# A change to a kernel

A Trainium2 kernel in raw Bass. Each change is traced through the code before it is run; then its result is given, and at the end why.

## The inputs

From the reference program:

~~~python
kernel_name = 'mk_sandwich_d2_jaxref_r8_8b0e7a'
~~~

The reference program's inputs, by name, type and shape:

~~~text
L0_attn_hidden_states: float32 [8, 256, 128]
L0_attn_Wq: float32 [128, 128]
L0_attn_bq: float32 [128]
L0_attn_Wqa: float32 [128, 16]
L0_attn_bqa: float32 [16]
L0_attn_Wk: float32 [128, 128]
L0_attn_bk: float32 [128]
L0_attn_Wka: float32 [128, 16]
L0_attn_bka: float32 [16]
L0_attn_Wt: float32 [128, 128]
L0_attn_bt: float32 [128]
L0_ffn_Wqkv: float32 [6, 128, 3072]
L0_ffn_q_scale: float32 [6, 64]
L0_ffn_k_scale: float32 [6, 64]
L0_ffn_Wo: float32 [6, 1024, 128]
L0_ffn_ln_g: float32 [6, 128]
L0_ffn_ln_b: float32 [6, 128]
L0_ffn_W1: float32 [6, 128, 682]
L0_ffn_b1: float32 [6, 682]
L0_ffn_W2: float32 [6, 341, 128]
L0_ffn_b2: float32 [6, 128]
L1_attn_W_left: float32 [256, 128]
L1_attn_conv_w: float32 [256, 1, 4]
L1_attn_conv_b: float32 [256]
L1_attn_W_delta: float32 [256, 256]
L1_attn_b_delta: float32 [256]
L1_attn_W_B: float32 [16, 256]
L1_attn_W_C: float32 [16, 256]
L1_attn_A_log: float32 [16]
L1_attn_W_right: float32 [256, 128]
L1_attn_ln_g: float32 [256]
L1_attn_ln_b: float32 [256]
L1_attn_W_out: float32 [128, 256]
L1_ffn_gate_w: float32 [128, 8]
L1_ffn_w1: float32 [8, 128, 512]
L1_ffn_w2: float32 [8, 512, 128]
~~~

## The kernel

This version passes the check below. Parts that the changes do not touch are left out, as marked.

~~~python
from contextlib import ExitStack
import numpy as np
import concourse.bass as bass
from concourse import mybir
F32 = mybir.dt.float32
ALU = mybir.AluOpType
ACT = mybir.ActivationFunctionType
AX = mybir.AxisListType
B, S, C = 8, 256, 128
T = B * S
CH = 512
NCH = T // CH
H0, DH0 = 16, 8
DEPTH, HEADS, DH, WIN = 6, 16, 64, 32
INNER = HEADS * DH
NP = HEADS // 2
UNIT = 512
NU = T // UNIT
# ... lines 19 to 26 left out
def view(buf, col, *pattern, p0=0, rows=128):
    a = buf[p0:p0 + rows, 0:1]
    return bass.AP(a.tensor, a.offset + col, [[a.ap[0][0], rows]] + [list(x) for x in pattern])
# ... lines 30 to 44 left out
    def sb(self, name, cols, rows=128):
        return self.mem.enter_context(self.nc.sbuf_tensor(name, [rows, cols], F32))
# ... lines 47 to 51 left out
class Norm:
# ... lines 53 to 70 left out
    def root(self, act, bank, eps, c):
        act.wait_ge(self.var, self.n + c + 1)
        act.activation(self.q[:, self.cols(c)], bank[:, :], ACT.Ln, bias=eps).then_inc(self.rs0, 1)
        act.wait_ge(self.rs0, self.n + c + 1)
        act.activation(self.q[:, self.cols(c)], self.q[:, self.cols(c)], ACT.Exp, scale=-0.5).then_inc(self.rs, 1)
    def scale(self, dve, dst, c):
        dve.wait_ge(self.cen, self.n + c + 1)
        dve.wait_ge(self.rs, self.n + c + 1)
        dve.tensor_tensor(dst[:, self.cols(c)], self.c[:, self.cols(c)], self.q[:, self.cols(c)], ALU.mult).then_inc(self.out, 1)
# ... lines 80 to 95 left out
    def vector_scale(self, dve, dst, add_to=None, added=None):
        for c in range(NCH):
            if add_to is not None and c:
                self.add(dve, dst, add_to, added, c - 1)
            self.scale(dve, dst, c)
# ... lines 101 to 106 left out
def additive_attention(nc, io, x, con):
    scale = 1.0 / float(np.sqrt(DH0))
    with Pool(nc) as m:
# ... lines 110 to 116 left out
        sb = m.sb("a_sb", 2, rows=H0)
        rc, raw = m.sb("a_rcp", B), m.sb("a_raw", B)
        prod = m.sb("a_prod", T)
        pool_q, pool_k = m.sb("a_poolq", B), m.sb("a_poolk", B)
        bank = m.banks("a_bank")
# ... lines 122 to 161 left out
        def _(act):
# ... lines 163 to 171 left out
            for turn in range(2):
                for b in range(B):
                    if b % 2 == 0:
                        act.wait_ge(s_low, turn * NCH + b // 2 + 2)
                    act.activation(w[:, b * S:b * S + S], bank[b // 2][0:H0, (b % 2) * S:(b % 2) * S + S], ACT.Exp,
                                   scale=scale, bias=low[:, b:b + 1], accum_out=sm[:, b:b + 1]).then_inc(s_exp, 1)
            for b in range(B):
                if b % 2 == 0:
                    act.wait_ge(s_pooled, NCH + b // 2 + 1)
                act.activation(h[:, b * S:(b + 1) * S], q[:, b * S:(b + 1) * S], ACT.Copy,
                               scale=pool_k[:, b:b + 1]).then_inc(s_wv, 1)
            n2.scalar(act, bank, con.eps)
        @block.vector
        def _(dve):
# ... lines 186 to 188 left out
            dve.tensor_scalar(sb[:, :], sbias[:, :], scale, None, ALU.mult).then_inc(s_low, 1)
            dve.wait_ge(s_low, 1)
            for turn, (src, pooled) in enumerate(((q, pool_q), (k, pool_k))):
                for c in range(NCH):
# ... lines 193 to 196 left out
                    dve.tensor_scalar(mx[:, two], mx[:, two], sbias[:, turn:turn + 1], -scale, ALU.add,
                                      ALU.mult).then_inc(s_max, 1)
                    dve.wait_ge(s_max, 2 * n + 2)
                    dve.tensor_scalar(low[:, two], mx[:, two], sb[:, turn:turn + 1], None, ALU.add).then_inc(s_low, 1)
                for c in range(NCH):
# ... lines 202 to 206 left out
                    dve.tensor_tensor(prod[:, a], bank[4 + c][:, :], src[:, a], ALU.mult).then_inc(s_prod, 1)
                    dve.wait_ge(s_prod, 3 * n + 2)
                    dve.tensor_reduce(raw[:, two], view(prod, c * CH, [S, 2], [1, S]), AX.X, ALU.add).then_inc(s_prod, 1)
                    dve.wait_ge(s_prod, 3 * n + 3)
                    dve.tensor_tensor(pooled[:, two], raw[:, two], rc[:, two], ALU.mult).then_inc(s_pooled, 1)
                    dve.wait_ge(s_pooled, n + 1)
                    if turn == 0:
                        dve.wait_ge(s_k, c + 1)
                        for b in (2 * c, 2 * c + 1):
                            dve.tensor_scalar(k[:, b * S:(b + 1) * S], k[:, b * S:(b + 1) * S], pool_q[:, b:b + 1],
                                              None, ALU.mult).then_inc(s_mqk, 1)
# ... lines 218 to 221 left out
                                         in1=q[:, c * CH:(c + 1) * CH], op0=ALU.add, op1=ALU.add).then_inc(s_y, 1)
            dve.wait_ge(s_y, NCH)
            n2.vector_centre(dve, bank, prod)
            n2.vector_scale(dve, h, x, s_x)
def need(eng, sem, value):
    if not isinstance(value, int) or value > 0:
        eng.wait_ge(sem, value)
def local_attention(nc, io, x, con):
    NI = DEPTH * NU
    LAST = NI - 1
    with Pool(nc) as m:
        YB = S + 1
        y = m.sb("y_t", B * YB)
        flat = m.sb("f_flat", T)
        ps = m.mem.enter_context(nc.psum_tensor("f_ps", [128, 8 * CH], F32))
        wq, wk, wv, wo = (m.sb(f"f_{n}", INNER) for n in ("wq", "wk", "wv", "wo"))
        w1, w2 = m.sb("f_w1", 2 * DI), m.sb("f_w2", 3 * C)
        cols = m.sb("f_cols", DEPTH * 13)
        fcol = m.sb("f_fcol", 9)
        base_c, base_s = m.sb("f_basec", 2 * S), m.sb("f_bases", 2 * S)
        tab_c, tab_s = m.sb("f_tabc", 2 * S), m.sb("f_tabs", 2 * S)
        same_head, ident = m.sb("f_same", C), m.sb("f_ident", C)
        mask, halves = m.sb("f_mask", 4 * 64), m.sb("f_halves", 2)
        maskb = m.mem.enter_context(nc.sbuf_tensor("f_maskb", [128, 4 * 64], mybir.dt.bfloat16))
        identb = m.mem.enter_context(nc.sbuf_tensor("f_identb", [128, C], mybir.dt.bfloat16))
        v = m.sb("f_v", 8 * CH)
        raw, sq, shuf = (m.sb(f"f_{n}", 2 * UNIT) for n in ("raw", "sq", "shuf"))
        rot = [m.sb(f"f_rot{b}", 2 * UNIT) for b in range(2)]
        rn = m.sb("f_rn", 4 * UNIT)
        KOFF = UNIT + WIN
        qk = [m.sb(f"f_qk{b}", KOFF + UNIT) for b in range(2)]
        s = [m.sb(f"f_s{b}", UNIT) for b in range(2)]
        mx, sm, rc = m.sb("f_max", 8), m.sb("f_sum", 8), m.sb("f_rcp", 8)
        ptz = m.sb("f_ptz", 8 * 96)
        o = m.sb("f_o", NP * UNIT)
        cen, sq2, xn = (m.sb(f"f_{n}", UNIT) for n in ("cen", "sq2", "xn"))
        gate, hid = m.sb("f_gate", 3 * UNIT), m.sb("f_hid", 3 * UNIT)
        sem = {n: m.sem("f_" + n) for n in (
            "const wv0 wv1 wqk0 wqk1 wo w1 w2 zero flat v_mm v a_mm raw sq n_mm ln rn shuf turned straight rot qk s_mm max "
            "shift exp sum rcp p t_mm ptz pv_mm o wo_mm y1 mean cen sq2 var ln2 rs2 scaled xn g_mm gelu h_mm hid "
            "w2_mm y2 fcol tab seen cross").split()}
        bank = lambda k, n=1: view(ps, k * CH, *([[CH, n]] if n > 1 else []), [1, CH])
        pair_of = lambda buf, col, p0=0, rows=128: view(buf, col, [S, 2], [1, S], p0=p0, rows=rows)
        shifted = lambda u: view(y, 2 * u * YB, [YB, 2], [1, S])
        tokens = lambda u, g: view(y, 2 * u * YB + g, [YB, 2], [1, S], p0=64 * g, rows=64)
        Y0, H0_, G0 = NU, 1, 1
        GBANK = (2, 0, 1)
        n2_out = o[:, T:2 * T]
        n2_bank = [bank(4 + c) for c in range(NCH)]
        added = m.sem("f_added")
        ended = lambda c: NI - NU + c + 1 + Y0
        def iterations(eng, slot, behind):
            for j in range(5, 8):
                slot(-1, NU - 1, j, False, True, False)
            for j in range(8):
                slot(0, 0, j, True, True, False)
            with eng.Fori(0, DEPTH - 1) as turn:
                for c in range(1, NU + 1):
                    for j in range(8):
                        slot(turn * NU + c, c % NU, j, True, True, True)
            for i in range(NI - NU + 1, LAST):
                for j in range(8):
                    slot(i, i % NU, j, True, True, True)
            for j in range(8):
                slot(LAST, NU - 1, j, True, False, True)
            for j in range(8):
                slot(NI, 0, j, False, False, True)
                behind(j)
        consts = [(cols[:, :], io["f_cols"]), (base_c[:, :], io["k_cos"]), (base_s[:, :], io["k_sin"]),
                  (same_head[:, :], io["k_same"]), (ident[:, :], io["k_ident"]), (mask[:, :], io["k_mask"]),
                  (halves[:, :], io["k_halves"])]
        n_const = 16 * len(consts)
        NL = NU * NP
        def load_in(sp, r, k):
            half = slice(k * CH, k * CH + CH)
            sp.dma_start(wq[:, half], io["f_wq"][r][:, half]).then_inc(sem[f"wqk{k}"], 16)
            sp.dma_start(wk[:, half], io["f_wk"][r][:, half]).then_inc(sem[f"wqk{k}"], 16)
            sp.dma_start(wv[:, half], io["f_wv"][r][:, half]).then_inc(sem[f"wv{k}"], 16)
        def load_out(sp, r):
            sp.dma_start(wo[:, :], io["f_wo"][r]).then_inc(sem["wo"], 16)
        def load_ffn(sp, r):
            sp.dma_start(w1[:, :], io["f_w1"][r]).then_inc(sem["w1"], 16)
            sp.dma_start(w2[:, :], io["f_w2"][r]).then_inc(sem["w2"], 16)
        def half_of(buf, g):
            a = buf[g:g + 1, 0:1]
            return bass.AP(a.tensor, a.offset, [[2 * a.ap[0][0], 64], [1, 2 * UNIT]])
        def swap(sp, n):
            need(sp, sem["raw"], n + 1)
            need(sp, sem["rot"], n)
            for g in range(2):
                sp.dma_start(half_of(shuf, g), half_of(raw, 1 - g)).then_inc(sem["shuf"], 16)
        def cross(sp, n):
            need(sp, sem["rn"], n + 1)
            need(sp, sem["qk"], n)
            for g in range(2):
                sp.dma_start(view(rn, S, [UNIT, 2], [1, S], p0=64 * g, rows=64),
                             view(rn, 2 * UNIT, [UNIT, 2], [1, S], p0=64 - 64 * g, rows=64)).then_inc(sem["cross"], 16)
        def layer(sp, r, first, more):
            for n in range(NL):
                swap(sp, r * NL + n)
                cross(sp, r * NL + n)
                if not first and n == 6:
                    need(sp, sem["wo_mm"], r * NU)
                    load_out(sp, r)
                if not first and n == 11:
                    need(sp, sem["h_mm"], r * NU * 3)
                    need(sp, sem["w2_mm"], r * NU)
                    load_ffn(sp, r)
                for k in range(2):
                    if more and n == NL - 5 + 4 * k:
                        need(sp, sem["a_mm"], r * NL + n + 1)
                        need(sp, sem["v_mm"], r * NL + n + 1)
                        load_in(sp, r + 1, k)
        n1 = Norm(m, con, "f_ln1", (o, o[:, T:2 * T]))
        n1_banks = [bank(k) for k in range(8)]
        n2 = Norm(m, con, "f_ln2", (v, v[:, T:2 * T]))
        body = ExitStack()
        block = body.enter_context(nc.Block())
        @block.sync
        def _(sp):
            load(sp, sem["const"], consts)
            load_in(sp, 0, 0)
            load_in(sp, 0, 1)
            load_out(sp, 0)
            load_ffn(sp, 0)
            layer(sp, 0, True, True)
            with sp.Fori(1, DEPTH - 1) as r:
                layer(sp, r, False, True)
            layer(sp, DEPTH - 1, False, False)
        @block.tensor
        def _(pe):
            def gather(sm_, value):
                if not isinstance(value, int) or value > 0:
                    pe.wait_ge(sm_, value)
                    pe.sem_inc(sem["seen"], 1)
            def values(i, m, q):
                need(pe, sem["y2"], i - NU + 1 + Y0)
                need(pe, sem[f"wv{q // 4}"], (i // NU) * 16 + 16)
                need(pe, sem["v"], i * 8 + q)
                if q == 0:
                    need(pe, sem["gelu"], i * 3 - 6 + 1 + G0)
                for b in range(2):
                    at = (2 * m + b) * YB + 64 * (q % 4)
                    mm = pe.matmul(view(ps, 2 * CH, [1, CH], p0=64 * b, rows=64), y[:, at:at + 64],
                                   wv[:, CH * (q // 4):CH * (q // 4) + CH], start=True, stop=True)
                mm.then_inc(sem["v_mm"], 1)
            def project(i, m, j):
                need(pe, sem["y2"], i - NU + 1 + Y0)
                need(pe, sem[f"wqk{j // 4}"], (i // NU) * 32 + 32)
                if j == 0:
                    need(pe, sem["gelu"], i * 3 - 6 + 3 + G0)
                need(pe, sem["ln"], i * 8 + j)
                pe.matmul(pair_of(ps, 0), wq[:, 128 * j:128 * j + 128], shifted(m), start=True, stop=True)
                pe.matmul(pair_of(ps, CH), wk[:, 128 * j:128 * j + 128], shifted(m), start=True,
# ... lines 376 to 381 stand in the diff
                            to = 64 * h if b == 0 else 64 - 64 * h
                            mm = pe.matmul(view(ps, CH * b + S * t, [1, S], p0=to, rows=64),
                                           same_head[64 * h:64 * h + 64, 64 * h:64 * h + 64],
                                           sq[64 * h:64 * h + 64, UNIT * t + S * b:UNIT * t + S * b + S], start=True, stop=True)
                mm.then_inc(sem["n_mm"], 1)
            def scores(i, j):
                gather(sem["qk"], i * 8 + j + 1)
                gather(sem["p"], i * 8 + j)
                if isinstance(i, int) and i + j == 0:
                    pe.wait_ge(sem["zero"], 2)
                    pe.sem_inc(sem["seen"], 1)
                t = qk[j % 2]
                for h in range(2):
                    pe.matmul(view(ps, (4 + h) * CH, [1, 256]), identb[:, :], maskb[:, :], start=True, stop=False,
                              skip_group_check=True)
                for w in range(UNIT // WIN):
                    for h in range(2):
                        keys = (view(t, KOFF + WIN * w, [-WIN, 2], [1, WIN], p0=64 * h, rows=64) if w % 2 == 0
                                else view(t, KOFF + WIN * (w - 1), [1, 2 * WIN], p0=64 * h, rows=64))
                        four, b = w // 4 % 2, w // 8
                        mm = pe.matmul(view(ps, (4 + h) * CH + (2 * four + b) * 64, [1, 64], p0=WIN * (w % 4), rows=WIN),
                                       t[64 * h:64 * h + 64, WIN * w:WIN * w + WIN], keys, start=False, stop=True,
                                       skip_group_check=True)
                mm.then_inc(sem["s_mm"], 1)
            def turn(i, j):
# ... lines 407 to 412 left out
            def mix(i, j):
                gather(sem["ptz"], i * 8 + j + 1)
                gather(sem["o"], i * 8 + j)
                if j % 4 == 0:
                    gather(sem["v"], i * 8 + j + 4)
                for p in range(4):
                    n = 96 if p < 3 else 64
                    for h in range(2):
                        for b in range(2):
                            mm = pe.matmul(view(ps, (6 + b) * CH + S * b + 64 * p, [1, n], p0=64 * h, rows=64),
# ... lines 423 to 426 left out
            def wo_part(i, lo, hi):
                need(pe, sem["o"], i * 8 + hi)
                if lo == 0:
                    need(pe, sem["wo"], (i // NU) * 16 + 16)
                    need(pe, sem["y2"], i + Y0)
                for j in range(lo, hi):
                    mm = pe.matmul(bank(3), wo[:, 128 * j:128 * j + 128], o[:, UNIT * j:UNIT * j + UNIT],
# ... lines 434 to 442 left out
            def gate_mm(i, f):
                if f == 0:
                    need(pe, sem["xn"], i + 1)
                    need(pe, sem["w1"], (i // NU) * 16 + 16)
# ... lines 447 to 455 left out
            def w2_mm(i):
                need(pe, sem["w2"], (i // NU) * 16 + 16)
                need(pe, sem["hid"], i * 3 + 3 + H0_)
                for f, (f0, n) in enumerate(FB):
                    mm = pe.matmul(bank(3), w2[0:n, f * C:f * C + C], hid[0:n, f * UNIT:f * UNIT + UNIT],
                                   start=(f == 0), stop=(f == 2))
                mm.then_inc(sem["w2_mm"], 1)
            def slot(i, m, j, run, more, before):
                k = i - 1
                has, u, a = (run, i, j + 2) if j < 6 else (more, i + 1, j - 6)
                had1, u1, b1 = (run, i, j - 1) if j >= 1 else (before, k, 7)
                had2, u2, b2 = (run, i, j - 2) if j >= 2 else (before, k, j + 6)
                mu, mk = (m if j < 6 else (m + 1) % NU), (m - 1) % NU
                if run:
                    scores(i, j)
                if before and j == 6:
                    need(pe, sem["ln"], i * 8 + 8 if run else 0)
# ... lines 473 to 476 left out
                if has:
# ... lines 478 to 492 left out
                if before and j == 7:
                    w2_mm(k)
                if has:
                    norms(u, a)
                if had1:
                    turn(u1, b1)
                if before and j == 5:
                    if run:
# ... lines 501 to 503 left out
                if before and j == 6:
                    hid_mm(k, 2)
            n1.tensor(pe, con.ones, n1_banks, x)
            pe.wait_ge(sem["const"], n_const)
            pe.wait_ge(sem["zero"], 1)
            pe.wait_ge(n1.out, n1.n + NCH)
            def behind(j):
                if j == 6:
                    n2.var_mm(pe, con.ones, n2_bank[0], 0)
                if j == 7:
                    n2.var_mm(pe, con.ones, n2_bank[1], 1)
                for c in {2: range(3), 7: range(3, 4)}.get(j, ()):
                    pe.wait_ge(sem["flat"], c + 1)
                    n2.mean_mm(pe, con.ones, n2_bank[c], flat, c)
                if j == 7:
                    n2.var_mm(pe, con.ones, n2_bank[2], 2)
                    n2.var_mm(pe, con.ones, n2_bank[3], 3)
            iterations(pe, slot, behind)
        @block.scalar
        def _(act):
            def value_copy(i, q):
                need(act, sem["v_mm"], i * 8 + q + 1)
                if q % 4 == 0:
                    need(act, sem["pv_mm"], i * 8 - 4 + q)
                act.activation(view(v, INNER * (q % 4) + CH * (q // 4), [1, CH]), bank(2), ACT.Copy).then_inc(sem["v"], 1)
# ... lines 529 to 535 stand in the diff
                act.activation(sq[:, :], raw[:, :], ACT.Square).then_inc(sem["sq"], 1)
            def inverse_norm(i, j):
                need(act, sem["n_mm"], i * 8 + j + 1)
                need(act, sem["qk"], i * 8 + j)
                act.activation(view(rn, 0, [UNIT, 4], [1, S]), view(ps, 0, [S, 4], [1, S]), ACT.Ln, scale=float(2.0 ** 20)).then_inc(sem["ln"], 1)
                need(act, sem["ln"], i * 8 + j + 1)
                act.activation(view(rn, 0, [UNIT, 4], [1, S]), view(rn, 0, [UNIT, 4], [1, S]), ACT.Exp, scale=-0.5,
                               bias=con.lift).then_inc(sem["rn"], 1)
            def spread(i, j):
                need(act, sem["t_mm"], i * 8 + j + 1)
                need(act, sem["pv_mm"], i * 8 + j)
                act.activation(view(ptz, 32, [96, 8], [1, 32]), view(ps, 6 * CH + 32, [64, 8], [1, 32]), ACT.Copy)
                act.activation(view(ptz, 0, [96, 8], [1, 32]), view(ps, 6 * CH, [64, 8], [1, 32]), ACT.Copy,
                               scale=halves[:, 0:1])
                act.activation(view(ptz, 64, [96, 7], [1, 32]), view(ps, 6 * CH + 64, [64, 7], [1, 32]), ACT.Copy,
                               scale=halves[:, 1:2]).then_inc(sem["ptz"], 1)
            def out_copy(i, j):
                need(act, sem["pv_mm"], i * 8 + j + 1)
                if j == 0:
                    need(act, sem["wo_mm"], i)
                act.activation(view(o, UNIT * j, [S, 2], [1, S]), view(ps, 6 * CH, [CH + S, 2], [1, S]),
                               ACT.Copy).then_inc(sem["o"], 1)
            def gelu(i, f):
                n = FB[f][1]
                need(act, sem["g_mm"], i * 3 + f + 1)
                act.activation(gate[0:n, f * UNIT:f * UNIT + UNIT], view(ps, GBANK[f] * CH, [1, CH], rows=n),
                               ACT.Gelu, bias=fcol[0:n, 5 + f:6 + f]).then_inc(sem["gelu"], 1)
            def slot(i, m, j, run, more, before):
                k = i - 1
                has, u, a = (run, i, j + 2) if j < 6 else (more, i + 1, j - 6)
                had1, u1, b1 = (run, i, j - 1) if j >= 1 else (before, k, 7)
                had2, u2, b2 = (run, i, j - 2) if j >= 2 else (before, k, j + 6)
                if j == 0 and m == 1:
                    nc.scalar.preload_act_table_set(ACT_SET)
                if before and j == 6:
# ... lines 571 to 576 left out
                if run:
                    need(act, sem["shift"], i * 8 + j + 1)
                    act.activation(view(ps, 4 * CH, [CH, 2], [1, S]), view(s[j % 2], 0, [S, 2], [1, S]),
                                   ACT.Exp, scale=8.0).then_inc(sem["exp"], 1)
                if had2 and j == 6:
                    out_copy(u2, b2)
                if has:
# ... lines 584 to 586 left out
                if has:
                    value_copy(u, a)
                if before and j == 4:
                    need(act, sem["var"], k + 1)
                    act.activation(sq2[:, :], bank(3), ACT.Ln, bias=con.eps).then_inc(sem["ln2"], 1)
                    need(act, sem["ln2"], k + 1)
                    act.activation(bank(3), sq2[:, :], ACT.Exp, scale=-0.5).then_inc(sem["rs2"], 1)
                if before and j == 5:
                    need(act, sem["scaled"], k + 1)
                    act.activation(xn[:, :], xn[:, :], ACT.Identity, scale=fcol[:, 0:1], bias=fcol[:, 1:2]).then_inc(sem["xn"], 1)
                if has:
                    inverse_norm(u, a)
                if had1:
                    spread(u1, b1)
                if before and j == 5:
                    gelu(k, 0)
            nc.scalar.preload_act_table_set(ACT_SET)
            n1.scalar(act, n1_banks, con.eps)
            act.wait_ge(sem["const"], n_const)
            def behind(j):
                if j == 5:
                    for c in range(3):
                        n2.square(act, c)
                if j == 6:
                    n2.root(act, n2_bank[0], con.eps, 0)
                if j == 7:
                    n2.root(act, n2_bank[1], con.eps, 1)
                    n2.square(act, 3)
                    n2.root(act, n2_bank[2], con.eps, 2)
                    n2.root(act, n2_bank[3], con.eps, 3)
# ... lines 617 to 636 stand in the diff
            def tables(i):
                need(dve, sem["straight"], i * 8)
                need(dve, sem["turned"], i * 8)
                for k in range(2):
                    for tab, base, n in ((tab_c, base_c, 0), (tab_s, base_s, 1)):
# ... lines 642 to 652 stand in the diff
                need(dve, sem["cross"], (i * 8 + j + 1) * 32)
                dve.scalar_tensor_tensor(out=view(qk[j % 2], 0, [KOFF, 2], [1, UNIT]), in0=view(rn, 0, [UNIT, 2], [1, UNIT]),
                                         scalar=1e12, in1=view(rot[j % 2], 0, [UNIT, 2], [1, UNIT]),
                                         op0=ALU.min, op1=ALU.mult).then_inc(sem["qk"], 1)
            def soft_a(i, j):
                t = s[j % 2]
                need(dve, sem["s_mm"], i * 8 + j + 1)
                dve.tensor_reduce(view(mx, 0, [4, 2], [1, 4]), view(ps, 4 * CH, [CH, 2], [64, 4], [1, 64]), AX.X,
                                  ALU.max).then_inc(sem["max"], 1)
                need(dve, sem["max"], i * 8 + j + 1)
                need(dve, sem["t_mm"], i * 8 + j - 1)
                dve.tensor_tensor(view(t, 0, [S, 2], [64, 4], [1, 64]), view(ps, 4 * CH, [CH, 2], [64, 4], [1, 64]),
                                  view(mx, 0, [4, 2], [1, 4], [0, 64]), ALU.subtract).then_inc(sem["shift"], 1)
            def soft_b(i, j):
                t = s[j % 2]
                need(dve, sem["exp"], i * 8 + j + 1)
                dve.tensor_reduce(view(sm, 0, [4, 2], [1, 4]), view(ps, 4 * CH, [CH, 2], [64, 4], [1, 64]), AX.X,
                                  ALU.add).then_inc(sem["sum"], 1)
                need(dve, sem["sum"], i * 8 + j + 1)
                dve.reciprocal(rc[:, :], sm[:, :]).then_inc(sem["rcp"], 1)
                need(dve, sem["rcp"], i * 8 + j + 1)
                dve.tensor_tensor(view(t, 0, [S, 2], [64, 4], [1, 64]), view(ps, 4 * CH, [CH, 2], [64, 4], [1, 64]),
                                  view(rc, 0, [4, 2], [1, 4], [0, 64]), ALU.mult).then_inc(sem["p"], 1)
            def hidden(i, f):
                n = FB[f][1]
                need(dve, sem["h_mm"], i * 3 + f + 1)
                need(dve, sem["gelu"], i * 3 + f + 1 + G0)
                dve.scalar_tensor_tensor(out=hid[0:n, f * UNIT:f * UNIT + UNIT], in0=view(ps, 3 * CH, [1, CH], rows=n),
                                         scalar=fcol[0:n, 2 + f:3 + f], in1=gate[0:n, f * UNIT:f * UNIT + UNIT],
                                         op0=ALU.add, op1=ALU.mult).then_inc(sem["hid"], 1)
            def slot(i, m, j, run, more, before):
                k = i - 1
                has, u, a = (run, i, j + 2) if j < 6 else (more, i + 1, j - 6)
                next1, u1, a1 = (run, i, j + 1) if j < 7 else (more, i + 1, 0)
                mk = (m - 1) % NU
                if run:
                    soft_a(i, j)
                if before and j == 6:
# ... lines 691 to 702 stand in the diff
                    need(dve, sem["wo_mm"], k + 1)
                    for g in range(2):
                        ins = dve.tensor_tensor(tokens(mk, g), tokens(mk, g), pair_of(ps, 3 * CH, 64 * g, 64), ALU.add)
                    ins.then_inc(sem["y1"], 1)
                if before and j == 3:
                    need(dve, sem["gelu"], k * 3 + G0)
                    dve.tensor_scalar(fcol[:, :], cols[:, bass.ds((k // NU) * 13 + 4, 9)], 1.0, None, ALU.mult).then_inc(sem["fcol"], 1)
# ... lines 710 to 717 stand in the diff
                    dve.tensor_tensor(xn[:, :], cen[:, :], bank(3), ALU.mult).then_inc(sem["scaled"], 1)
                if before and j == 7:
                    need(dve, sem["w2_mm"], k + 1)
                    for g in range(2):
                        ins = dve.scalar_tensor_tensor(out=tokens(mk, g), in0=pair_of(ps, 3 * CH, 64 * g, 64),
                                                       scalar=fcol[64 * g:64 * g + 64, 8:9], in1=tokens(mk, g),
                                                       op0=ALU.add, op1=ALU.add)
                    ins.then_inc(sem["y2"], 1)
            dve.sem_inc(sem["y2"], Y0)
            dve.sem_inc(sem["hid"], H0_)
            dve.sem_inc(sem["gelu"], G0)
            dve.memset(view(y, 0, [YB, B], [1, 1], p0=64, rows=64), 0.0)
            for t in qk:
                mm = dve.memset(t[:, UNIT:KOFF], 0.0)
            mm.then_inc(sem["zero"], 1)
            n1.vector_centre(dve, n1_banks, x)
            for c in range(NCH):
                dve.wait_ge(n1.cen, n1.n + c + 1)
                dve.wait_ge(n1.rs, n1.n + c + 1)
                for g in range(2):
                    ins = dve.tensor_tensor(tokens(c, g), pair_of(n1.c, c * CH, 64 * g, 64),
                                            pair_of(n1.q, c * CH, 64 * g, 64), ALU.mult)
                ins.then_inc(n1.out, 1)
            dve.wait_ge(n1.out, n1.n + NCH)
            dve.wait_ge(sem["zero"], 1)
# ... lines 743 to 745 left out
            def behind(j):
                for c in {1: range(3), 7: range(3, 4)}.get(j, ()):
                    dve.wait_ge(sem["y2"], ended(c))
                    for g in range(2):
                        ins = dve.tensor_scalar(pair_of(flat, c * CH, 64 * g, 64), tokens(c, g), 1.0, None, ALU.mult)
# ... lines 751 to 754 left out
                for c in range(NCH if j == 7 else 0):
                    n2.scale(dve, n2_out, c)
# ... lines 757 to 759 left out
def state_space(nc, io, x, con):
    BF16 = mybir.dt.bfloat16
    K = DN // 128
    with Pool(nc) as m:
        ps = m.mem.enter_context(nc.psum_tensor("s_ps", [128, 8 * CH], F32))
# ... lines 765 to 778 left out
        bank = lambda k, n=1, rows=128: view(ps, k * CH, [1, n * CH], rows=rows)
        sem = {n: m.sem("s_" + n) for n in (
            "load pick left_mm left conv xl right_mm gate dpre_mm dpre dabs dexp dlog bc_mm bc split "
            "a_in a0 a1 a2 zero dx fin b_mm c_mm c_in decay drive scan prod acc gated mean cen sq var lv rstd nrm aff o_mm o").split()}
# ... lines 783 to 800 left out
        def _(pe):
# ... lines 802 to 857 left out
            pe.wait_ge(sem["split"], 12)
            spread(0, 0, 0)
            for b, (h, k) in enumerate(BLOCKS):
# ... lines 861 to 873 left out
                if b + 1 < len(BLOCKS):
                    if b == 1:
                        pe.wait_ge(sem["split"], 24)
# ... lines 877 to 903 left out
        def _(act):
# ... lines 905 to 935 left out
            act.activation(ae[:, :], ae[:, :], ACT.Exp, scale=-1.0).then_inc(sem["a1"], 1)
            act.wait_ge(sem["a1"], 1)
            act.activation(al[:, :], ae[:, :], ACT.Ln, bias=1.0).then_inc(sem["a2"], 1)
            def soft(h):
                for k in range(K):
                    a = slice(k * T + h * H, k * T + h * H + H)
                    act.wait_ge(sem["dabs"], 2 * K * (h + 1))
                    act.activation(left[:, a], left[:, a], ACT.Exp, scale=-1.0).then_inc(sem["dexp"], 1)
                    act.wait_ge(sem["dexp"], h * K + k + 1)
                    act.activation(left[:, a], left[:, a], ACT.Ln, bias=1.0).then_inc(sem["dlog"], 1)
# ... lines 946 to 951 left out
            def step(h, k, i, n, par):
                need(act, sem["scan"], i)
                act.activation(view(ps, DB * CH + 1, [S, B // 2], [1, S - 1]),
                               view(delta, k * T + h * H + 1, [S, B // 2], [1, S - 1]),
                               ACT.Exp, scale=aneg[:, bass.ds(n, 1)]).then_inc(sem["decay"], 1)
# ... lines 957 to 973 left out
            def affine(c):
                for k in range(K):
                    act.wait_ge(sem["nrm"], K * c + k + 1)
                    act.activation(ysum[:, part(k, c)], ysum[:, part(k, c)], ACT.Identity, scale=cols[:, 8 * k + 6:8 * k + 7],
                                   bias=cols[:, 8 * k + 7:8 * k + 8]).then_inc(sem["aff"], 1)
            for c in range(NCH):
                a = slice(c * CH, c * CH + CH)
                act.wait_ge(sem["var"], c + 1)
                act.activation(z[:, a], bank(c), ACT.Ln, bias=con.eps).then_inc(sem["lv"], 1)
                act.wait_ge(sem["lv"], c + 1)
                act.activation(z[:, a], z[:, a], ACT.Exp, scale=-0.5).then_inc(sem["rstd"], 1)
# ... lines 985 to 992 left out
        def _(pool):
            pool.wait_ge(sem["load"], n_load)
            pool.tensor_copy(pick[:, :], dx[0:96, :]).then_inc(sem["pick"], 1)
            def step(i, par):
# ... lines 997 to 999 left out
                pool.tensor_tensor(prod[par][:, :], st[par][:, :], cs[par][:, :], ALU.mult).then_inc(sem["prod"], 1)
# ... lines 1001 to 1006 left out
        def _(dve):
# ... lines 1008 to 1010 left out
            for c in range(NCH):
                for k in range(K):
# ... lines 1013 to 1015 left out
                    dve.tensor_scalar(delta[:, part(k, c)], left[:, part(k, c)], tap(3), tap(4), ALU.mult,
                                      ALU.add).then_inc(sem["conv"], 1)
                    for s in range(1, 4):
                        dve.wait_ge(sem["conv"], n + s)
                        dve.scalar_tensor_tensor(out=view(delta, at + s, [S, 2], [1, S - s]),
                                                 in0=view(left, at, [S, 2], [1, S - s]), scalar=tap(3 - s),
                                                 in1=view(delta, at + s, [S, 2], [1, S - s]),
                                                 op0=ALU.mult, op1=ALU.add).then_inc(sem["conv"], 1)
            def split(c):
                a, n = slice(c * CH, c * CH + CH), 6 * c
                dve.wait_ge(sem["bc"], c + 1)
                dve.tensor_copy(parts[0:32, a], bc[:, a]).then_inc(sem["split"], 1)
                dve.wait_ge(sem["split"], n + 1)
                dve.tensor_tensor(res[:, a], bc[:, a], parts[0:32, a], ALU.subtract).then_inc(sem["split"], 1)
                dve.wait_ge(sem["split"], n + 2)
                dve.tensor_copy(bc_part[:, a], res[:, a]).then_inc(sem["split"], 1)
                dve.wait_ge(sem["split"], n + 3)
                dve.tensor_tensor(bc[:, a], res[:, a], bc_part[:, a], ALU.subtract).then_inc(sem["split"], 1)
                dve.tensor_copy(parts[32:64, a], bc_part[:, a]).then_inc(sem["split"], 1)
                dve.wait_ge(sem["split"], n + 4)
                dve.tensor_copy(parts[64:96, a], bc[:, a]).then_inc(sem["split"], 1)
            split(0)
            split(1)
# ... lines 1039 to 1043 left out
            dve.tensor_scalar(aneg[:, :], aneg[:, :], -1.0, None, ALU.mult).then_inc(sem["a_in"], 1)
            dve.wait_ge(sem["pick"], 1)
            def drives(h):
                for k in range(K):
# ... lines 1048 to 1055 left out
                    dve.tensor_tensor(dx[:, a], delta[:, a], xl[:, a], ALU.mult).then_inc(sem["dx"], 1)
                dve.wait_ge(sem["dx"], 3 * K * (h + 1))
            drives(0)
            split(2)
# ... lines 1060 to 1062 left out
            def drive(h, k, i, par):
                dve.wait_ge(sem["b_mm"], i + 1)
                need(dve, sem["prod"], i - 1)
                dve.tensor_tensor(st[par][:, :], dx[:, k * T + h * H:k * T + h * H + H], view(ps, BB * CH, [1, H]),
                                  ALU.mult).then_inc(sem["drive"], 1)
            def scan(i, par):
                dve.wait_ge(sem["drive"], i + 1)
                dve.wait_ge(sem["decay"], i + 1)
                dve.tensor_tensor_scan(st[par][:, :], view(ps, DB * CH, [1, H]), st[par][:, :], 0.0, ALU.mult,
                                       ALU.add).then_inc(sem["scan"], 1)
            def gated(b):
# ... lines 1074 to 1076 left out
                dve.tensor_tensor(ysum[:, a], gate[:, a], view(ps, YB * CH, [1, H]), ALU.mult).then_inc(sem["gated"], 1)
# ... lines 1078 to 1081 left out
            for b, (h, k) in enumerate(BLOCKS):
# ... lines 1083 to 1093 left out
                if b == 0:
                    split(3)
# ... lines 1096 to 1102 left out
            for c in range(NCH):
                dve.wait_ge(sem["rstd"], c + 1)
                for k in range(K):
                    dve.wait_ge(sem["sq"], K * c + k + 1)
                    dve.tensor_tensor(ysum[:, part(k, c)], ysum[:, part(k, c)], z[:, c * CH:c * CH + CH], ALU.mult).then_inc(sem["nrm"], 1)
# ... lines 1108 to 1110 left out
def experts(nc, io, x, con):
    BE, HB = B * E8, HID // 128
    with Pool(nc) as m:
        ps = m.mem.enter_context(nc.psum_tensor("e_ps", [128, 8 * CH], F32))
# ... lines 1115 to 1127 left out
        bank = lambda k, n=CH, col=0, rows=128: view(ps, k * CH + col, [1, n], rows=rows)
        load_s, w_s = m.sem("e_load"), [m.sem(f"e_weights{b}") for b in range(2)]
        names = ("score max sub exp sum rcp prob zn_mm zn row_mm row top strike mark count slot back_mm sn hot gather xin "
                 "weigh turn_mm back h_mm h y_mm y out_mm out").split()
        sem = {n: m.sem("e_" + n) for n in names}
# ... lines 1133 to 1152 left out
        def _(pe):
# ... lines 1154 to 1173 left out
            def gather(g):
                pe.wait_ge(sem["hot"], 2 * g + 2)
                for b in (2 * g, 2 * g + 1):
                    if b == 0:
                        pe.wait_ge(sem["zn"], 4)
                    if b >= 2:
                        pe.wait_ge(sem["xin"], b - 1)
                    for half in range(2):
                        t = 2 * b + half
                        at = half * 1024 + (b % 2) * CH
                        mm = pe.matmul(bank(b % 2), zn[:, 128 * t:128 * t + 128], hot[g % 2][:, at:at + CH],
                                       start=(half == 0), stop=(half == 1))
                    mm.then_inc(sem["gather"], 1)
# ... lines 1187 to 1196 left out
            gather(0)
            for g in range(4):
                if g < 3:
                    gather(g + 1)
# ... lines 1201 to 1232 left out
        def _(act):
# ... lines 1234 to 1236 left out
            act.activation(pn[:, :], pn[:, :], ACT.Exp).then_inc(sem["exp"], 1)
# ... lines 1238 to 1245 left out
            for g in range(4):
                for b in (2 * g, 2 * g + 1):
                    act.wait_ge(sem["gather"], b + 1)
# ... lines 1249 to 1265 left out
        def _(pool):
            for g in range(4):
                for half in range(2):
# ... lines 1269 to 1271 left out
                    pool.tensor_tensor(view(hotp[g % 2], half * 1024, [CAP, 16], [1, CAP]),
                                       view(hot[g % 2], half * 1024, [CAP, 16], [1, CAP]),
                                       view(pn, half * BE + 2 * g * E8, [1, 16], [0, CAP]), ALU.mult).then_inc(sem["weigh"], 1)
        @block.vector
        def _(dve):
# ... lines 1277 to 1291 left out
            dve.tensor_tensor(p3, p3, view(rc, 0, [1, 16], [0, E8]), ALU.mult).then_inc(sem["prob"], 1)
# ... lines 1293 to 1305 left out
            dve.tensor_tensor(slot[:, :], slot[:, :], mark[:, :], ALU.mult).then_inc(sem["slot"], 1)
# ... lines 1307 to 1312 left out
            for g in range(4):
                for half in range(2):
                    if g >= 2:
                        dve.wait_ge(sem["gather"], 2 * (g - 1))
# ... lines 1317 to 1320 left out
            with dve.Fori(0, E8 // 2) as g:
                for b in range(2):
                    dve.wait_ge(sem["y_mm"], g * 2 + b + 3)
                    for r in range(2):
                        ins = dve.tensor_scalar(yout[64 * b:64 * b + 64, bass.ds(g * 1024 + r * CH, CH)],
                                                view(ps, (4 + b) * CH, [1, CH], p0=64 * r, rows=64), 1.0, None, ALU.mult)
# ... lines 1327 to 1335 left out
        def sb(name, cols, rows=128):
            return ctx.enter_context(nc.sbuf_tensor(name, [rows, cols], F32))
# ... lines 1338 to 1369 left out
def constants():
# ... lines 1371 to 1385 left out
    for name, t in (("k_cos", np.cos(freqs)), ("k_sin", np.sin(freqs) * sign)):
        qk = np.concatenate([(t * xscale).T[order], (t * (f(1.0) / xscale)).T[order]], 1)
        k[name] = np.ascontiguousarray(np.tile(qk, (2, 1)).astype(f))
# ... lines 1389 to 1391 left out
    seen = np.where(own, c % WIN <= i, c % WIN >= i)
    first = seen & (own | (np.arange(128)[:, None] >= WIN))
    k["k_mask"] = np.concatenate([np.where(z, f(0), f(NEG)) for z in (first, first, seen, seen)], 1)
# ... lines 1395 to 1454 left out
~~~

## The check

Each version is built for the chip and then run in the instruction-level simulator with its race detector on. The run must end, and the outputs must be finite and agree with the reference within bounds. A version can fail by a data race, a semaphore race, a deadlock, NaN or inf, wrong values, a read of memory that it has not written, or a refusal by the build. The simulator fills memory that was never written with NaN and refuses most reads of bytes that still belong to an earlier tile.

## Change 1, to the kernel above

~~~diff
--- before.py
+++ after.py
@@ -376,6 +376,7 @@
                           stop=True).then_inc(sem["a_mm"], 1)
             def norms(i, j):
                 gather(sem["sq"], i * 8 + j + 1)
+                gather(sem["straight"], i * 8 + j + 1)
                 for t in range(2):
                     for b in range(2):
                         for h in range(2):
@@ -529,7 +530,6 @@
             def raw_copy(i, j):
                 need(act, sem["a_mm"], i * 8 + j + 1)
                 need(act, sem["shuf"], (i * 8 + j) * 32)
-                need(act, sem["straight"], i * 8 + j)
                 act.activation(view(raw, 0, [UNIT, 2], [1, UNIT]), bank(0, 2), ACT.Copy).then_inc(sem["raw"], 1)
                 need(act, sem["raw"], i * 8 + j + 1)
                 need(act, sem["n_mm"], i * 8 + j)
@@ -617,20 +617,19 @@
             iterations(act, slot, behind)
         @block.gpsimd
         def _(pool):
-            def straight(i, j):
-                need(pool, sem["raw"], i * 8 + j + 1)
+            def turned(i, j):
+                need(pool, sem["shuf"], (i * 8 + j + 1) * 32)
                 need(pool, sem["tab"], i // NU + 1)
-                need(pool, sem["qk"], i * 8 + j - 1)
+                pool.tensor_tensor(view(shuf, 0, [S, 4], [1, S]), view(shuf, 0, [S, 4], [1, S]),
+                                   view(tab_s, 0, [S, 2], [0, 2], [1, S]), ALU.mult).then_inc(sem["turned"], 1)
+                need(pool, sem["turned"], i * 8 + j + 1)
+                need(pool, sem["straight"], i * 8 + j + 1)
                 t = rot[j % 2]
-                pool.tensor_tensor(view(t, 0, [S, 4], [1, S]), view(raw, 0, [S, 4], [1, S]),
-                                   view(tab_c, 0, [S, 2], [0, 2], [1, S]), ALU.mult).then_inc(sem["straight"], 1)
-                need(pool, sem["straight"], i * 8 + j + 1)
-                need(pool, sem["turned"], i * 8 + j + 1)
                 pool.tensor_tensor(t[:, :], t[:, :], shuf[:, :], ALU.add).then_inc(sem["rot"], 1)
             def slot(i, m, j, run, more, before):
                 has, u, a = (run, i, j + 2) if j < 6 else (more, i + 1, j - 6)
                 if has:
-                    straight(u, a)
+                    turned(u, a)
             iterations(pool, slot, lambda j: None)
         @block.vector
         def _(dve):
@@ -642,11 +641,12 @@
                         ins = dve.tensor_scalar(tab[:, k * S:k * S + S], base[:, k * S:k * S + S],
                                                 cols[:, bass.ds((i // NU) * 13 + (2 * k + n), 1)], None, ALU.mult)
                 ins.then_inc(sem["tab"], 1)
-            def rotate(i, j):
-                need(dve, sem["shuf"], (i * 8 + j + 1) * 32)
+            def straight(i, j):
+                need(dve, sem["a_mm"], i * 8 + j + 1)
                 need(dve, sem["tab"], i // NU + 1)
-                dve.tensor_tensor(view(shuf, 0, [S, 4], [1, S]), view(shuf, 0, [S, 4], [1, S]),
-                                  view(tab_s, 0, [S, 2], [0, 2], [1, S]), ALU.mult).then_inc(sem["turned"], 1)
+                need(dve, sem["qk"], i * 8 + j - 1)
+                dve.tensor_tensor(view(rot[j % 2], 0, [S, 4], [1, S]), view(ps, 0, [S, 4], [1, S]),
+                                  view(tab_c, 0, [S, 2], [0, 2], [1, S]), ALU.mult).then_inc(sem["straight"], 1)
             def normalise(i, j):
                 need(dve, sem["rot"], i * 8 + j + 1)
                 need(dve, sem["rn"], i * 8 + j + 1)
@@ -691,12 +691,14 @@
                     hidden(k, 0)
                 if before and j == 7:
                     hidden(k, 2)
+                if j == 6 and more and m == NU - 1:
+                    tables(i + 1)
+                if has:
+                    straight(u, a)
+                if next1:
+                    normalise(u1, a1)
                 if run:
                     soft_b(i, j)
-                if next1:
-                    normalise(u1, a1)
-                if j == 6 and more and m == NU - 1:
-                    tables(i + 1)
                 if before and j == 6:
                     hidden(k, 1)
                 if before and j == 2:
@@ -710,8 +712,6 @@
                     need(dve, sem["mean"], k + 1)
                     need(dve, sem["y1"], k + 1)
                     dve.tensor_tensor(pair_of(cen, 0), shifted(mk), pair_of(ps, 3 * CH), ALU.subtract).then_inc(sem["cen"], 1)
-                if has:
-                    rotate(u, a)
                 if before and j == 4:
                     need(dve, sem["rs2"], k + 1)
                     need(dve, sem["fcol"], k + 1)
~~~

### Trace

1. The diff, in order.
 - PE `norms` gains `gather(sem["straight"], i * 8 + j + 1)` before its writes to banks 0 and 1.
 - ACT `raw_copy` loses its wait on `straight`.
 - Pool loses the cosine product. It gains the in-place sine product on `shuf` (sem `turned`) and keeps the add into `rot[j % 2]`, with waits on `shuf`, `tab`, `turned` and `straight`.
 - DVE loses `rotate` and gains `straight`, which reads PSUM banks 0-1 and `tab_c`, writes `rot[j % 2]`, and waits on `a_mm`, `tab` and `qk`.
 - The DVE slot order becomes `tables`, `straight`, `normalise`, `soft_b`, and the late `rotate` call goes.

2. Operands. `straight` reads `view(ps, 0, [S, 4], [1, S])`, columns 0..1023. `project` fills banks 0 and 1 through `pair_of(ps, 0)` and `pair_of(ps, CH)`, and `raw_copy` moves them unchanged into `raw` with UNIT = CH = 512. The product therefore sees the same values as before. The table `[S, 2], [0, 2], [1, S]` counts 2*2*256 = 1024. It is fp32 with one PSUM input, legal for DVE. Pool's operands `shuf`, `tab_s` and `rot` are all SBUF, so its PSUM ban is not touched.

3. Does removing the wait in `raw_copy` expose `raw`? Its readers are now the `swap` DMAs and ACT's own Square. The DMAs are covered by `need(act, sem["shuf"], (i * 8 + j) * 32)`: for index 5 that is 160, so swaps 0..4 have landed. Pool no longer reads `raw`, so the removed wait guarded nothing that remains.

4. Can `norms` overwrite banks 0-1 under a reader? Index 2 waits `sq` >= 3, which follows `raw`, and `straight` >= 3. Both readers are complete before the write. The next `project` waits `ln`, after `n_mm`. At j == 6 the wait `ln` >= i*8+8 also follows `norms(i, 7)`, which waited `straight`. The gate products into banks 0 and 1 therefore cannot meet a late `straight`. The overwrite question closes on the new gather.

5. `rot` reuse. `straight(2)` writes rot[0] after `qk` >= 1, so `normalise(0)`, which read rot[0], has finished. Index 3 needs `qk` >= 2. Pool's add of index 2 waits `straight` >= 3, and `normalise(2)` waits `rot` >= 3. With index 191, `qk` >= 190 covers index 189, the same parity. Each same-buffer pair is ordered.

6. `shuf` reuse. Swap n waits `rot` >= n, so Pool's add n-1 has read `shuf`. Pool waits 32(n+1) before multiplying in place, when exactly swaps 0..n have been issued; swap n+1 cannot start before `rot` n+1. Two swaps never share the count. Between the two Pool instructions stands `need(pool, sem["turned"], i * 8 + j + 1)`, so the read-after-write has a completion wait.

7. Tables. At slot(-1, 6), `tables(0)` waits for nothing, increments `tab` to 1, and only then does `straight(0, 0)` wait `tab` >= 1. Had `tables` stayed below, this would hang; it was moved above. At slot(3, 6), m = 3, `tables(4)` waits `straight` >= 32 and `turned` >= 32. DVE issued index (3,7) = number 31 at slot 5, and Pool's `turned` 31 depends on `shuf` 32*32, on ACT's raw of slot 5 and on the add of index 30. None of them lies behind slot 6 on DVE. The new tables are written after all old readers.

8. Does the DVE order form a cycle? Slot (0,0): `soft_a(0)` needs `scores(0)`, which needs `normalise(0)` from slot(-1,7). `straight(2)` needs `a_mm` >= 3; PE issues `project(2)` after `scores(0)` and needs `ln` >= 2, made by ACT in slot(-1,7) after `norms(1)`, which needs `straight(1)` from that same earlier slot. `normalise(1)` needs `rot` 2, `rn` 2 and `cross` 64, none behind `soft_b(0)`: cross(1) waits `qk` >= 1. `soft_b(0)` needs `exp`, which needs `shift`, issued already. `norms(2)` on PE then finds `straight` 3. No cycle appears.

9. A middle trip with the feed-forward work, j = 6. DVE does `soft_a`, `hidden(k, 0)`, `straight(i+1, 0)`, `normalise(i, 7)`, `soft_b`, `hidden(k, 1)`. `project(i+1, 0)` waits gelu 3(i+1)-6+3+1 = 3i+1, all three of k = i-1. Gelu depends on PE's gate products, not on DVE work below `straight`. `hid_mm(k, 2)` is at PE's slot end, after `project`. At j = 7, `hidden(k, 2)` stays above `straight`, and `w2_mm` stands between the `project` block and `norms`. Lines 473-476 and 478-492 of PE are left out; a wait there on the same slot's `y1` or `cen`, ahead of `project`, would matter, but printed lines show none.

10. Moving `normalise(j+1)` before `soft_b(j)`: it overwrites qk[(j+1) % 2], last read by `scores(j-1)`. `soft_a(j)` has already waited `s_mm` i*8+j+1, so that read is over. `soft_b` touches banks 4-5, `sm`, `rc` and `s`, none shared with `normalise`. At the end, slot(LAST, 6) and (LAST, 7) have `more` False; no straight or turned is issued on either engine, so counts agree at 192.

11. Can two engines be in banks 0-1 together? ACT's `raw_copy` and DVE's `straight` of one index both start from `a_mm` >= i*8+j+1, and nothing orders them now. Before, Pool read `raw` in SBUF instead. Both are reads, so no value depends on the order and a happens-before comparison has no write in the pair. The Trainium skill's PSUM page, however, counts ScalarE read with VectorE read of one bank and quadrant as a collision on hardware, with wrong data. This stays open: the check's race detector would have to treat read against read as a bank conflict. The step finds a real hardware hazard, whose visibility in the simulator is uncertain.

12. The new `gather` also increments `seen`. The printed lines contain no wait on `seen`, so the extra increments meet none.

13. Weighing. Buffers, tables, counts and order of the moved work all close. The riskiest new access is DVE's read of banks 0-1: against PE writes it closes on `gather(sem["straight"], i * 8 + j + 1)`, and against ACT only by both being reads. The forecast is a pass, with the unordered pair of bank reads as the main route to a failure, reported as a race, and an unseen PE wait as the lesser one.

Verdict before the run: it passes the check (chance of passing: 62 in 100).

### Result

The version failed with a data race.

~~~text
PsumBankConflict: PSUM bank conflict (core 0): DVE READ(f_ps) and the earlier Activation READ(f_ps) both use PSUM bank 0, partitions 0-31, and nothing orders them: the earlier instruction is Activation instruction #69 and engine DVE is only synchronized with Activation instructions through #68.
Prior Instruction I-7604 : ACT Activation wait:S[f_a_mm]>=1 out=[dt.float32@f_raw_set:[[1024, 128], [1, 1024]]] in=[dt.float32@f_ps_set:[[4096, 128], [1, 1024]], 0, 1, 0] func=ActivationFunctionType.Copy  update:S[f_raw]++1
Current Instruction I-9987 : DVE TensorTensor wait:S[f_tab]>=1 out=[dt.float32@f_rot0_set:[[1024, 128], [1, 1024]]] in=[dt.float32@f_ps_set:[[4096, 128], [1, 1024]], dt.float32@f_tabc_set:[[512, 128], [256, 2], [0, 2], [1, 256]]] op=AluOpType.mult  update:S[f_straight]++1
~~~

## Trying a fix

Step 11 left this fault open: `raw_copy`, Activation #69 (I-7604), and `straight`, DVE I-9987, both read bank 0 after `f_a_mm`, with nothing between them. DVE must wait for that index's `raw` increment, which also covers `a_mm`. Reversing the order would bring back the ACT wait that the change removed.

~~~diff
--- before.py
+++ after.py
@@ -643,5 +643,5 @@
                 ins.then_inc(sem["tab"], 1)
             def straight(i, j):
-                need(dve, sem["a_mm"], i * 8 + j + 1)
+                need(dve, sem["raw"], i * 8 + j + 1)
                 need(dve, sem["tab"], i // NU + 1)
                 need(dve, sem["qk"], i * 8 + j - 1)
~~~

The `raw` increment completes with ACT's read, so `straight` follows it; the next `raw_copy` already follows `straight` through `norms`, `n_mm`, `ln` and `project`. Counts match, one increment per index, all from ACT. The new risk is a cycle: `raw_copy` comes after the slot's Exp, but that needs only `shift` from `soft_a`, above `straight`, and its `shuf` count belongs to the previous index. Left-out ACT lines ahead of it, or another hidden fault, remain the doubt. Chance of passing: 86 in 100.

The patched version passed the check.

The run confirms that `straight` waiting on `raw` meets the check without a deadlock; the patched version was not run on a chip. The patch cures the fault and gives up the overlap of the two reads. Its cause misdescribes the reverse order: the removed wait was `i * 8 + j`, which stops at the previous index, so reversing needs `i * 8 + j + 1`. The forecast's place for `raw_copy` behind Exp guesses at left-out lines.

## Why change 1 failed

The deciding rule comes from the message and agrees with the Trainium skill's PSUM page: two engines on one bank and quadrant must be ordered, reads against reads included. A shared wait on `a_mm` gives no such order.

A chip would be harmed too if the reads overlap (not run): the page measured `PSUM_COLLISION` and wrong data for ScalarE read with VectorE read.

The original kernel was protected because the cosine product ran on Pool from `raw` in SBUF.

The trace in hindsight. Step 11 went wrong in its weighing. It found the exact pair and cited the hardware rule, then reasoned that "a happens-before comparison has no write in the pair" and left the checker's view open. Step 13 built the pass on that, closing the risk against ACT "only by both being reads". This was assumed without support, since the PSUM page that step 11 itself cites includes reads against reads. With `need(act, sem["a_mm"], i * 8 + j + 1)` and `need(dve, sem["a_mm"], i * 8 + j + 1)` side by side, the missing order was certain on every schedule, from index 0 on.

Step 4 is right about PE's writes, but it sets the two readers only against a writer and never against each other. The counts in steps 3, 5, 7 and 9 recount correctly: 160, 190, 32 and 3i+1. Step 8's finding of no cycle holds in the patched version's run as well, with `straight` now waiting on ACT.

To carry over. When a product is moved from an SBUF copy to a direct PSUM read on a second engine, check that the two engines' reads of one bank and quadrant are ordered by a completion semaphore. A shared wait on the producing matmul orders neither against the other, and read against read still counts as a bank conflict.
